# A change to a kernel

A Trainium2 kernel in raw Bass for eight cores. Each change is traced through the code before it is run; then its result is given, and at the end why.

## The inputs

From the reference program:

~~~python
kernel_name = 'mk_sandwich_d1_jaxref_4096_957ae6'
~~~

The reference program's inputs, by name, type and shape, before any split over the cores:

~~~text
L0_attn_u: float32 [4, 4096, 4096]
L0_attn_Lambda_ri: float32 [64, 2]
L0_attn_p_ri: float32 [64, 2]
L0_attn_q_ri: float32 [64, 2]
L0_attn_Vc_ri: float32 [64, 64, 2]
L0_attn_Ct_ri: float32 [1, 64, 2]
L0_attn_Bp: float32 [64, 1]
L0_attn_D: float32 [1]
L0_attn_log_step: float32 [1]
L0_ffn_gate_qweight: int32 [512, 11008]
L0_ffn_gate_scales: float32 [32, 11008]
L0_ffn_gate_qzeros: int32 [32, 1376]
L0_ffn_gate_g_idx: int32 [4096]
L0_ffn_up_qweight: int32 [512, 11008]
L0_ffn_up_scales: float32 [32, 11008]
L0_ffn_up_qzeros: int32 [32, 1376]
L0_ffn_up_g_idx: int32 [4096]
L0_ffn_down_qweight: int32 [1376, 4096]
L0_ffn_down_scales: float32 [86, 4096]
L0_ffn_down_qzeros: int32 [86, 512]
L0_ffn_down_g_idx: int32 [11008]
~~~

## The kernel

This version passes the check below. Parts that the changes do not touch are left out, as marked.

~~~python
import numpy as np
import ml_dtypes
import concourse.bass as bass
import concourse.mybir as mybir
from concourse.bass_utils import run_bass_kernel_spmd
F32 = mybir.dt.float32
BF16 = mybir.dt.bfloat16
U16 = mybir.dt.uint16
AF = mybir.ActivationFunctionType
ALU = mybir.AluOpType
P = 128
D = 4096
TOK = 2048
NT = TOK // P
INTER = 11008
NCH = INTER // P
EPS = 1e-5
NPL = 4
NG = 8
NBANK = 5
GB = [5, 6, 3, 4]
UB = [0, 1, 2, 7]
XSB = 7
NGRP = 22
RING = 4
NMG = 8
NKB = 11
TGW = 16384
UNITS = [(mg, kb) for mg in range(NMG) for kb in range(NKB)]
REM = [(0, 0), (2, 0), (0, 1), (2, 1), (1, 0), (1, 1)]
def inter_order():
    out = []
    for c in range(NCH):
        p = np.arange(P)
        if c < 80:
            kb, r = divmod(c, 8)
            s, h = divmod(r, 2)
            out.append(1024 * kb + 8 * p + 4 * h + s)
        else:
            third, nib = REM[c - 80]
            out.append(10240 + 2 * (128 * third + p) + nib)
    return np.concatenate(out)
def build_program():
    nc = bass.Bass("TRN2", target_bir_lowering=False)
    def dram_in(name, shape, dt):
        return nc.dram_tensor(name, list(shape), dt, kind="ExternalInput")
# ... lines 47 to 57 left out
    zq_h = {m: dram_in("zq" + m, [P, 736], U16) for m in "gu"}
    qd_h = dram_in("qwd", [NMG, NKB, P, 1024], U16)
    sd_h = dram_in("scd", [NCH, D], F32)
    zqd_h = dram_in("zqd", [P, 688], U16)
# ... lines 62 to 64 left out
    out_h = nc.dram_tensor("out", [TOK, D], F32, kind="ExternalOutput")
    x1_h = nc.dram_tensor("x1_scr", [TOK, D], F32, kind="Internal")
    kpad_h = nc.dram_tensor("kpad_scr", [4224], BF16, kind="Internal")
    zc_h = {m: nc.dram_tensor("zc_" + m, [NCH, D], U16, kind="Internal") for m in "gu"}
    zcd_h = nc.dram_tensor("zc_d", [NCH, D], U16, kind="Internal")
    hs_h = nc.dram_tensor("h_scr", [4, P, NCH, 512], BF16, kind="Internal")
    wd_h = nc.dram_tensor("wd_scr", [NMG, P, NCH, 512], BF16, kind="Internal")
    base = (nc.sbuf_base + 31) // 32 * 32
    top = nc.sbuf_top
    def sba(name, shape, dt, at):
        nbytes = int(np.prod(shape[1:])) * mybir.dt.size(dt)
        assert at % 32 == 0 and base + at + nbytes <= top, (name, at, nbytes)
        return nc.alloc_sbuf_tensor_at(name, list(shape), dt, offset=base + at)
    def run(start, end):
        cur = [start]
        def place(name, shape, dt):
            at = (cur[0] + 31) // 32 * 32
            cur[0] = at + int(np.prod(shape[1:])) * mybir.dt.size(dt)
            assert cur[0] <= end, (name, cur[0], end)
            return sba(name, shape, dt, at)
        return place
    XT = 4096
    R0 = XT + 131072
    keep = run(0, XT)
    ident = keep("ident", [P, P], BF16)
    ssm = keep("ssm_s", [P, 12], F32)
# ... lines 91 to 98 left out
    st4 = [keep(f"st4_{i}", [P, 48], F32) for i in range(4)]
    xt = sba("xt", [P, 65536], BF16, XT)
    xps = xt[:].ap[0][0]
    def xt_ap(col, dims):
        return bass.AP(xt[:].tensor, xt[:].offset + col, [[xps, P]] + dims)
    def ubf(c):
        return xt[:, 3 * TGW + c * 512 + 256:3 * TGW + c * 512 + 384]
    def uT(c):
        return xt[:, 3 * TGW + c * 512 + 384:3 * TGW + c * 512 + 512]
    pa = run(XT, XT + 32768)
    tan = pa("tan_s", [P, 2048], F32)
    dd = pa("dd", [P, 2048], F32)
    den = pa("den", [P, 2048], F32)
    rr = pa("rr", [P, 2048], F32)
    pz = run(XT + 32768, XT + 65536)
    zs = {m: pz("zs" + m, [P, 736], U16) for m in "gu"}
    zu = {m: pz("zu" + m, [P, 2752], U16) for m in "gu"}
    zsd = pz("zsd", [P, 688], U16)
    zud = pz("zud", [P, 2752], U16)
    pb = run(XT + 65536, XT + 98304)
    dr = pb("dr", [P, 2048], F32)
    tab128 = pb("tab128_s", [P, 544], F32)
    tab32 = pb("tab32_s", [32, 608], F32)
    vct = pb("vct_s", [64, 256], F32)
    bp = pb("bp_s", [64, 1], F32)
    kk = pb("kk", [P, 256], F32)
    step = pb("step", [P, 1], F32)
    sig = pb("sig", [P, 1], F32)
    nsig = pb("nsig", [P, 1], F32)
    lam = pb("lam", [P, 2], F32)
    l2 = pb("l2", [P, 1], F32)
    sc1 = pb("sc1", [P, 1], F32)
    pr4 = [pb(f"pr{i}", [P, 4], F32) for i in range(4)]
    vab = pb("vab", [P, 8], F32)
    vr2 = pb("vr2", [P, 16], F32)
    vd2 = pb("vd2", [P, 16], F32)
    w1 = pb("w1", [P, 32], F32)
    ta = [pb(f"ta{i}", [P, 32], F32) for i in range(8)]
    nn = pb("nn", [P, 32], F32)
    rn = pb("rn", [P, 32], F32)
    kr = pb("kr", [P, 32], F32)
    ki = pb("ki", [P, 32], F32)
    aa = [pb(f"aa{i}", [P, 32], F32) for i in range(2)]
    m12 = pb("m12", [32, 512], F32)
    ktb = pb("ktb", [32, P], BF16)
    toep = sba("toep", [P, D], BF16, R0)
    xb = [sba(f"xb{i}", [P, D], F32, R0 + 8192 + 16384 * i) for i in range(3)]
    xr = [sba(f"xr{i}", [P, 1024], F32, R0 + 57344 + 4096 * i) for i in range(2)]
    x1n = sba("x1n", [P, D], BF16, R0 + 65536)
    p0 = run(R0, R0 + 8192)
    silu = [p0(f"silu{i}", [P, 512], F32) for i in range(4)]
    p1 = run(R0 + 24576, R0 + 40960)
    p2 = run(R0 + 40960, R0 + 57344)
    p3 = run(R0 + 8192, R0 + 24576)
    wt = {"g": p1("wt_g", [P, D], BF16), "u": p2("wt_u", [P, D], BF16)}
    qw = {"g": [p1("qw_g0", [P, 1024], U16), p3("qw_g1", [P, 1024], U16)],
          "u": [p2("qw_u0", [P, 1024], U16), p3("qw_u1", [P, 1024], U16)]}
    sc = {"g": [p1("sc_g0", [P, 512], F32), p3("sc_g1", [P, 512], F32)],
          "u": [p2("sc_u0", [P, 512], F32), p3("sc_u1", [P, 512], F32)]}
    zz = {"g": [p1("zz_g0", [P, 512], U16), p3("zz_g1", [P, 512], U16)],
          "u": [p1("zz_u0", [P, 512], U16), p3("zz_u1", [P, 512], U16)]}
    t16 = [p1("t16a", [P, 1024], U16), sba("t16b", [P, 1024], U16, R0 + 73728)]
    hT = p3("hT", [P, TOK], BF16)
    qd = p3("qd", [P, 1024], U16)
    p4 = run(R0 + 55296, R0 + 65536)
    sd = p4("sd", [P, 1536], F32)
    zd = p4("zd", [P, 1536], U16)
    wdo = sba("wdo", [P, D], BF16, R0 + 65536)
    hb = sba("hb", [P, NCH * 512], BF16, XT)
    orow = [sba(f"orow{i}", [P, D], F32, at) for i, at in
            enumerate([XT + 88064, XT + 104448, R0 + 8192, R0 + 24576])]
    xrow = [sba("xrow0", [P, D], F32, R0 + 40960), sba("xrow1", [P, D], F32, XT + 120832)]
    ring = [sba(f"ring{i}", [P, 2048], BF16, R0 + 57344 + 4096 * i) for i in range(RING)]
    pbank = [nc.psum_tensor(f"pb{i}", [P, 512], F32).__enter__() for i in range(8)]
    def pbf(i):
        return pbank[i][:].bitcast(BF16)
    def colap(t, off, dims, rows=P):
        a = t[:]
        return bass.AP(a.tensor, a.offset + off, [[a.ap[0][0], rows]] + dims)
    def twice(t, n):
        return colap(t, 0, [[0, 2], [1, n]])
    sems = {}
    for nm in ["d_par", "d_tan", "d_tab", "d_id", "d_z", "d_zst", "d_kp", "d_toep",
               "d_x00", "d_x01", "d_x10", "d_x11", "d_x20", "d_x21",
               "d_xr0", "d_xr1", "d_x1s0", "d_x1s1",
               "d_g0", "d_g1", "d_u0", "d_u1", "d_wl", "d_wst", "d_hst",
               "d_hl0", "d_hl1", "d_hl2", "d_hl3",
               "d_r0", "d_r1", "d_r2", "d_r3", "d_xw0", "d_xw1",
               "d_o0", "d_o1", "d_o2", "d_o3",
               "p_a", "p_u", "p_conv", "p_xs", "p_g", "p_up", "p_d",
               "v_seq", "v_a", "v_vec", "v_rec", "v_z", "v_s1", "v_y", "v_s2", "v_x1", "v_s3",
               "v_wg", "v_wu", "v_wd", "v_h", "v_s4", "v_f",
               "a_seq", "a_a", "a_s1", "a_un", "a_uT", "a_r2", "a_nbx", "a_x1n", "a_xt",
               "a_silu", "a_ev", "a_f"]:
        sems[nm] = nc.alloc_semaphore(name=nm)
    for q in range(NGRP):
        sems[f"d_h{q}"] = nc.alloc_semaphore(name=f"d_h{q}")
    S = type("S", (), sems)
    d_x = [[S.d_x00, S.d_x01], [S.d_x10, S.d_x11], [S.d_x20, S.d_x21]]
    d_xr = [S.d_xr0, S.d_xr1]
    d_x1s = [S.d_x1s0, S.d_x1s1]
    d_w = {"g": [S.d_g0, S.d_g1], "u": [S.d_u0, S.d_u1]}
    d_hl = [S.d_hl0, S.d_hl1, S.d_hl2, S.d_hl3]
    d_r = [S.d_r0, S.d_r1, S.d_r2, S.d_r3]
    d_xw = [S.d_xw0, S.d_xw1]
    d_o = [S.d_o0, S.d_o1, S.d_o2, S.d_o3]
    d_h = [sems[f"d_h{q}"] for q in range(NGRP)]
    v_w = {"g": S.v_wg, "u": S.v_wu}
    p_c = {"g": S.p_g, "u": S.p_up}
    seen = {}
    def W(eng, tag, sem, val):
        if val <= 0 or seen.get((tag, sem.name), 0) >= val:
            return
        seen[(tag, sem.name)] = val
        eng.wait_ge(sem, val)
    def n_g(t, g):
        return NG * t + NG - g
    def tg_outer(m, i):
        return (m == "g" and i == 0) or (m == "u" and i == NCH - 1)
    def n_plane(m, i, s):
        if s == NPL - 1:
            return 7 * i + 7
        return 7 * i + (4 + s if tg_outer(m, i) else 1 + s)
    def n_bank(m, i, tg):
        if tg_outer(m, i) and tg < 3:
            return 7 * i + tg + 1
        return 7 * i + 4 + tg
    def n_wgrp(M, q):
        return 25 * M + (25 if q == NGRP - 1 else q + 1)
    def n_obank(M, tt):
        return 25 * M + 22 + tt
    def extra(i):
        return 1 <= i <= 6
    def units_by(i):
        return min(len(UNITS), i + 1 + min(i, 6))
    blk = nc.Block().__enter__()
    @blk.sync
    def _(sy):
        sy.dma_start(out=ssm[:], in_=sp_h.ap()).then_inc(S.d_par, 16)
        sy.dma_start(out=vct[:], in_=vct_h.ap()).then_inc(S.d_par, 16)
        sy.dma_start(out=bp[:], in_=bp_h.ap()).then_inc(S.d_par, 16)
        for h in range(2):
            sy.dma_start(out=tan[64 * h:64 * h + 64, :],
                         in_=bass.AP(tan_h, 2048 * h, [[0, 64], [1, 2048]])
                         ).then_inc(S.d_tan, 16)
        sy.dma_start(out=tab128[:], in_=tab128_h.ap()).then_inc(S.d_tab, 16)
        sy.dma_start(out=tab32[:], in_=tab32_h.ap()).then_inc(S.d_tab, 16)
        sy.dma_start(out=ident[:], in_=idb_h.ap()).then_inc(S.d_id, 16)
        sy.dma_start(out=bass.AP(kpad_h, 0, [[P, 1], [1, P]]),
                     in_=zero_h.ap()).then_inc(S.d_kp, 16)
        def load_x(t):
            for h in range(2):
                sy.dma_start(out=xb[t % 3][:, 2048 * h:2048 * h + 2048],
                             in_=bass.AP(x_h, t * P * D + 2048 * h, [[D, P], [1, 2048]])
                             ).then_inc(d_x[t % 3][h], 16)
        load_x(0)
# ... lines 255 to 258 left out
        sy.wait_ge(S.v_a, 6)
        sy.dma_start(out=bass.AP(kpad_h, P, [[P, 32], [1, P]]),
                     in_=ktb[:]).then_inc(S.d_kp, 16)
        sy.wait_ge(S.d_kp, 32)
        sy.dma_start(out=toep[:], in_=bass.AP(kpad_h, 1, [[1, P], [1, D]])
                     ).then_inc(S.d_toep, 16)
        load_x(2)
        def load_xr(t, q):
            W(sy, "sy", S.v_x1, 4 * t + q - 1)
            sy.dma_start(out=xr[q % 2][:],
                         in_=bass.AP(x_h, t * P * D + 1024 * q, [[D, P], [1, 1024]])
                         ).then_inc(d_xr[q % 2], 16)
        def store_x1(t, h):
            sy.wait_ge(S.v_x1, 4 * t + 2 * h + 2)
            sy.dma_start(out=bass.AP(x1_h, t * P * D + 2048 * h, [[D, P], [1, 2048]]),
                         in_=xb[t % 3][:, 2048 * h:2048 * h + 2048]
                         ).then_inc(d_x1s[h], 16)
        def load_w(m, i):
            W(sy, "sy", v_w[m], NPL * (i - 1))
            ds = d_w[m][i % 2]
            sy.dma_start(out=qw[m][i % 2][:],
                         in_=bass.AP(qw_h[m], i * P * 1024, [[1024, P], [1, 1024]])
                         ).then_inc(ds, 16)
            sy.dma_start(out=sc[m][i % 2][:],
                         in_=bass.AP(sc_h[m], i * D, [[512, 8], [0, 16], [1, 512]])
                         ).then_inc(ds, 16)
            sy.dma_start(out=zz[m][i % 2][:],
                         in_=bass.AP(zc_h[m], i * D, [[512, 8], [0, 16], [1, 512]])
                         ).then_inc(ds, 16)
        load_xr(0, 0)
        load_xr(0, 1)
        sy.wait_ge(S.v_z, 3)
        for m in "gu":
            sy.dma_start(out=bass.AP(zc_h[m], 0, [[32, P], [D, NCH], [1, 32]]),
                         in_=zu[m][:]).then_inc(S.d_zst, 16)
        sy.dma_start(out=bass.AP(zcd_h, 0, [[2752, P], [1, 2752]]),
                     in_=zud[:]).then_inc(S.d_zst, 16)
        for m_ in range(NT):
# ... lines 297 to 322 left out
        def load_unit(u):
            mg, kb = UNITS[u]
            sy.dma_start(out=qd[:], in_=bass.AP(qd_h, (mg * NKB + kb) * P * 1024,
                                                [[1024, P], [1, 1024]])
                         ).then_inc(S.d_wl, 16)
            if kb < 10:
                at = 8 * kb * D + 512 * mg
                sy.dma_start(out=sd[:, 0:512],
                             in_=bass.AP(sd_h, at, [[D, 8], [0, 16], [1, 512]])
                             ).then_inc(S.d_wl, 16)
                sy.dma_start(out=zd[:, 0:512],
                             in_=bass.AP(zcd_h, at, [[D, 8], [0, 16], [1, 512]])
                             ).then_inc(S.d_wl, 16)
                return
            for k, third in enumerate((0, 2, 1)):
                at = (80 + 2 * third) * D + 512 * mg
                sy.dma_start(out=sd[:, 512 * k:512 * k + 512],
                             in_=bass.AP(sd_h, at, [[D, 2], [0, 64], [1, 512]])
                             ).then_inc(S.d_wl, 16)
                sy.dma_start(out=zd[:, 512 * k:512 * k + 512],
                             in_=bass.AP(zcd_h, at, [[D, 2], [0, 64], [1, 512]])
                             ).then_inc(S.d_wl, 16)
        def store_unit(u):
            mg, kb = UNITS[u]
            n = 8 if kb < 10 else 6
            sy.wait_ge(S.v_wd, NPL * (u + 1))
            sy.dma_start(out=bass.AP(wd_h, mg * P * NCH * 512 + 8 * kb * 512,
                                     [[NCH * 512, P], [1, 512 * n]]),
                         in_=wdo[:, 0:512 * n]).then_inc(S.d_wst, 16)
        def store_h(i):
            sy.wait_ge(S.v_h, 4 * i + 4)
            sy.dma_start(out=bass.AP(hs_h, 512 * i, [[NCH * 512, P], [P * NCH * 512, 4], [1, 512]]),
                         in_=hT[:].rearrange("p (a b) -> p a b", a=4)).then_inc(S.d_hst, 16)
        def load_ring(n):
            M, q = divmod(n, NGRP)
            if n >= RING:
                W(sy, "sy", S.p_d, n_wgrp((n - RING) // NGRP, (n - RING) % NGRP))
            wide = min(4, NCH - 4 * q) * 512
            sy.dma_start(out=ring[n % RING][:, 0:wide],
                         in_=bass.AP(wd_h, (M % NMG) * P * NCH * 512 + q * 2048,
                                     [[NCH * 512, P], [1, wide]])
                         ).then_inc(d_r[n % RING], 16)
        def load_h(b, q):
            wide = min(4, NCH - 4 * q) * 512
            sy.dma_start(out=hb[:, q * 2048:q * 2048 + wide],
                         in_=bass.AP(hs_h, b * P * NCH * 512 + q * 2048,
                                     [[NCH * 512, P], [1, wide]])
                         ).then_inc(d_h[q], 16)
        load_unit(0)
        done = 0
        for i in range(NCH):
            if i + 1 < NCH:
                load_w("g", i + 1)
                load_w("u", i + 1)
            if i > 0:
                store_h(i - 1)
            for u in range(done, units_by(i)):
                store_unit(u)
                if u + 1 < len(UNITS):
                    load_unit(u + 1)
            done = units_by(i)
            if i == NCH - 3:
                sy.wait_ge(S.d_wst, 16 * len(UNITS))
                for n in range(RING):
                    load_ring(n)
        sy.wait_ge(S.d_hst, 16 * (NCH - 1))
        for q in range(NGRP):
            W(sy, "sy", S.p_up, n_bank("u", NCH - 1, q // 8))
            if q == NGRP - 1:
                for tg in range(4):
                    sy.wait_ge(S.v_h, 4 * (NCH - 1) + tg + 1)
                    sy.dma_start(out=bass.AP(hs_h, tg * P * NCH * 512 + 512 * (NCH - 1),
                                             [[NCH * 512, P], [1, 512]]),
                                 in_=hT[:, 512 * tg:512 * tg + 512]).then_inc(d_hl[tg], 16)
                sy.wait_ge(d_hl[0], 16)
            load_h(0, q)
        for tg in range(1, 4):
            sy.wait_ge(d_hl[tg], 16)
        for n in range(RING, 4 * NMG * NGRP):
            load_ring(n)
            b, k = divmod(n - RING, NMG * NGRP)
            if k >= 7 * NGRP and b < 3:
                load_h(b + 1, k - 7 * NGRP)
    @blk.gpsimd
    def _(g):
        for h in range(2):
            g.wait_ge(d_x1s[h], 16 * NT)
        g.wait_ge(S.p_up, 7 * NCH)
        g.wait_ge(S.v_h, 4 * NCH)
        g.wait_ge(S.d_wst, 16 * len(UNITS))
        def load_xrow(j):
            g.dma_start(out=xrow[j % 2][:], in_=bass.AP(x1_h, j * P * D, [[D, P], [1, D]])
                        ).then_inc(d_xw[j % 2], 16)
        load_xrow(0)
        load_xrow(1)
        for j in range(NT):
            for h in range(2):
                g.wait_ge(S.v_f, 2 * j + h + 1)
                g.dma_start(out=bass.AP(out_h, j * P * D + 2048 * h, [[D, P], [1, 2048]]),
                            in_=orow[j % 4][:, 2048 * h:2048 * h + 2048]
                            ).then_inc(d_o[j % 4], 16)
            if j + 2 < NT:
                load_xrow(j + 2)
        for tt in range(4):
            g.wait_ge(d_o[tt], 128)
    @blk.scalar
    def _(sc_):
        seq = 0
        sc_.wait_ge(S.d_par, 48)
        sc_.activation(out=step[:], in_=ssm[:, 10:11], func=AF.Exp).then_inc(S.a_a, 1)
        for p in range(4):
            sc_.wait_ge(S.v_a, 2)
            sc_.activation(out=den[:, 512 * p:512 * p + 512], in_=dd[:, 512 * p:512 * p + 512],
                           func=AF.Square).then_inc(S.a_a, 1)
        def norm_u(t):
            nonlocal seq
            sc_.wait_ge(S.v_s1, t + 1)
            sc_.activation(out=r1[:, t:t + 1], in_=mv1[:, 2 * t + 1:2 * t + 2], func=AF.Ln,
                           bias=eps_t[:, 0:1]).then_inc(S.a_seq, 1)
            seq += 1
            sc_.wait_ge(S.a_seq, seq)
            sc_.activation(out=r1[:, t:t + 1], in_=r1[:, t:t + 1], func=AF.Exp,
                           scale=-0.5).then_inc(S.a_seq, 1)
            seq += 1
            sc_.wait_ge(S.a_seq, seq)
            sc_.mul(b1[:, t:t + 1], nm1[:, t:t + 1], r1[:, t:t + 1]).then_inc(S.a_seq, 1)
            seq += 1
            sc_.mul(s1[:, t:t + 1], ssm[:, 11:12], r1[:, t:t + 1]).then_inc(S.a_s1, 1)
            sc_.wait_ge(S.a_seq, seq)
            W(sc_, "a", S.p_u, NG * t)
            for h in (1, 0):
                sc_.activation(out=xt_ap(3 * TGW + 383 + 8192 * h, [[512, 16], [-1, 128]]),
                               in_=xb[t % 3][:, 2048 * h:2048 * h + 2048].rearrange(
                                   "p (a b) -> p a b", a=16),
                               func=AF.Identity, scale=r1[:, t:t + 1],
                               bias=b1[:, t:t + 1]).then_inc(S.a_un, 1)
        def copy_u(t, g):
            W(sc_, "a", S.p_u, n_g(t, g))
            if t > 0:
                W(sc_, "a", S.p_conv, n_g(t - 1, g))
            sc_.activation(out=xt_ap(3 * TGW + 4 * g * 512 + 384, [[512, 4], [1, 128]]),
                           in_=pbf(5 + g % 2)[:, 0:512].rearrange("p (a b) -> p a b", a=4),
                           func=AF.Identity).then_inc(S.a_uT, 1)
        def copy_x(t, s):
            sc_.wait_ge(S.p_xs, 4 * t + s + 1)
            W(sc_, "a", S.d_zst, 48)
            if t == NT - 2:
                W(sc_, "a", S.p_u, NG * NT)
            if t == NT - 1:
                W(sc_, "a", S.p_conv, NG * NT)
            sc_.activation(out=xt_ap((t // 4) * TGW + 8 * s * 512 + (t % 4) * 128,
                                     [[512, 8], [1, 128]]),
                           in_=pbf(XSB).rearrange("p (a b) -> p a b", a=8),
                           func=AF.Identity).then_inc(S.a_xt, 1)
        def scale_y(t):
            nonlocal seq
            sc_.wait_ge(S.v_s2, t + 1)
            sc_.activation(out=r2[:, t:t + 1], in_=mv2[:, 2 * t + 1:2 * t + 2], func=AF.Ln,
                           bias=eps_t[:, 0:1]).then_inc(S.a_seq, 1)
            seq += 1
            sc_.wait_ge(S.a_seq, seq)
            sc_.activation(out=r2[:, t:t + 1], in_=r2[:, t:t + 1], func=AF.Exp,
                           scale=-0.5).then_inc(S.a_r2, 1)
            sc_.wait_ge(S.a_r2, t + 1)
            sc_.mul(nbx[:, t:t + 1], nm2[:, t:t + 1], r2[:, t:t + 1]).then_inc(S.a_nbx, 1)
# ... lines 488 to 506 left out
                               bias=b3[:, t:t + 1]).then_inc(S.a_x1n, 1)
        norm_u(0)
        for g in range(NG - 1, -1, -1):
            copy_u(0, g)
        for t in range(NT + 1):
            if t >= 1:
                scale_y(t - 1)
            if t + 1 < NT:
                norm_u(t + 1)
            if t >= 1:
                norm_x1(t - 1)
            more = t + 1 < NT
            if more:
                copy_u(t + 1, 7)
                copy_u(t + 1, 6)
                copy_u(t + 1, 5)
                copy_u(t + 1, 4)
            if t >= 1:
                copy_x(t - 1, 0)
            if more:
                copy_u(t + 1, 3)
            if t >= 1:
                copy_x(t - 1, 1)
            if more:
                copy_u(t + 1, 2)
            if t >= 1:
                copy_x(t - 1, 2)
            if more:
                copy_u(t + 1, 1)
            if t >= 1:
                copy_x(t - 1, 3)
            if more:
                copy_u(t + 1, 0)
        for i in range(NCH):
            for tg in range(4):
                sc_.wait_ge(S.p_g, n_bank("g", i, tg))
                W(sc_, "a", S.v_h, 4 * (i - 1) + tg + 1)
                sc_.activation(out=silu[tg][:], in_=pbank[GB[tg]][:],
                               func=AF.Silu).then_inc(S.a_silu, 1)
        for b in range(4):
            for mg in range(NMG):
                M = b * NMG + mg
                banks = GB if M % 2 == 0 else UB
                for tt in range(4):
                    sc_.wait_ge(S.p_d, n_obank(M, tt))
                    if M == 0:
                        W(sc_, "a", S.p_up, 7 * NCH)
                        for tg in range(4):
                            W(sc_, "a", d_hl[tg], 16)
                    if mg == 0:
                        W(sc_, "a", d_o[tt], 32 * b)
                    sc_.activation(out=orow[tt][:, 512 * mg:512 * mg + 512],
                                   in_=pbank[banks[tt]][:],
                                   func=AF.Identity).then_inc(S.a_ev, 1)
            for tt in range(4):
                j = 4 * b + tt
                sc_.wait_ge(S.v_s4, j + 1)
                sc_.activation(out=r4[:, j:j + 1], in_=mv4[:, 2 * j + 1:2 * j + 2], func=AF.Ln,
                               bias=eps_t[:, 0:1]).then_inc(S.a_seq, 1)
                seq += 1
                sc_.wait_ge(S.a_seq, seq)
                sc_.activation(out=r4[:, j:j + 1], in_=r4[:, j:j + 1], func=AF.Exp,
                               scale=-0.5).then_inc(S.a_seq, 1)
                seq += 1
                sc_.wait_ge(S.a_seq, seq)
                W(sc_, "a", S.a_nbx, j + 1)
                sc_.activation(out=c4[:, j:j + 1], in_=nm4[:, j:j + 1], func=AF.Identity,
                               scale=r4[:, j:j + 1], bias=nbx[:, j:j + 1]).then_inc(S.a_seq, 1)
                seq += 1
                sc_.wait_ge(S.a_seq, seq)
                for h in range(2):
                    half = orow[tt][:, 2048 * h:2048 * h + 2048]
                    sc_.activation(out=half, in_=half, func=AF.Identity,
                                   scale=r4[:, j:j + 1], bias=c4[:, j:j + 1]).then_inc(S.a_f, 1)
    @blk.vector
    def _(v):
        seq = 0
        def self_tick(inst):
            nonlocal seq
            inst.then_inc(S.v_seq, 1)
            seq += 1
        self_tick(v.memset(eps_t[:], EPS))
        self_tick(v.memset(vr2[:], 0.0))
        self_tick(v.memset(vd2[:], 0.0))
        v.wait_ge(S.a_a, 1)
        self_tick(v.tensor_scalar(out=sig[:], in0=step[:], scalar1=0.5, scalar2=None, op0=ALU.mult))
        self_tick(v.tensor_scalar(out=nsig[:], in0=step[:], scalar1=-0.5, scalar2=None, op0=ALU.mult))
        v.wait_ge(S.v_seq, seq)
        v.tensor_scalar(out=lam[:], in0=ssm[:, 0:2], scalar1=sig[:, 0:1], scalar2=None,
                        op0=ALU.mult).then_inc(S.v_a, 1)
        v.wait_ge(S.d_tan, 32)
        v.wait_ge(S.v_a, 1)
        v.tensor_scalar(out=dd[:], in0=tan[:], scalar1=lam[:, 1:2], scalar2=None,
                        op0=ALU.subtract).then_inc(S.v_a, 1)
        self_tick(v.tensor_tensor(out=l2[:], in0=lam[:, 0:1], in1=lam[:, 0:1], op=ALU.mult))
        self_tick(v.tensor_tensor(out=sc1[:], in0=lam[:, 0:1], in1=nsig[:], op=ALU.mult))
        v.wait_ge(S.p_a, 1)
        self_tick(v.tensor_copy(out=ssm[:, 6:8], in_=pbank[1][:, 0:2]))
        l_re = colap(ssm, 2, [[2, 2], [0, 2]])
        l_im = colap(ssm, 3, [[2, 2], [0, 2]])
# ... lines 607 to 609 left out
        def p22(i):
            return colap(pr4[i], 0, [[2, 2], [1, 2]])
# ... lines 612 to 630 left out
        def stats_x(t):
            for h in range(2):
                v.wait_ge(d_x[t % 3][h], 16 * (t // 3 + 1))
                for k in range(4 * h, 4 * h + 4):
                    self_tick(v.bn_stats(out=st1[t % 2][:, 6 * k:6 * k + 6],
                                         in_=xb[t % 3][:, 512 * k:512 * k + 512]))
            v.wait_ge(S.v_seq, seq)
            self_tick(v.bn_aggr(out=mv1[:, 2 * t:2 * t + 2], in_=st1[t % 2][:]))
            v.wait_ge(S.v_seq, seq)
            v.tensor_scalar(out=nm1[:, t:t + 1], in0=mv1[:, 2 * t:2 * t + 1], scalar1=-1.0,
                            scalar2=None, op0=ALU.mult).then_inc(S.v_s1, 1)
# ... lines 642 to 655 left out
        def kc(k):
            return colap(kk, k, [[8, 32]])
# ... lines 658 to 727 left out
        def stats_y(t):
            v.wait_ge(S.v_seq, seq)
            self_tick(v.bn_aggr(out=mv2[:, 2 * t:2 * t + 2], in_=st2[t % 2][:]))
            v.wait_ge(S.v_seq, seq)
            v.tensor_scalar(out=nm2[:, t:t + 1], in0=mv2[:, 2 * t:2 * t + 1], scalar1=-1.0,
                            scalar2=None, op0=ALU.mult).then_inc(S.v_s2, 1)
# ... lines 734 to 749 left out
        def take_y(t):
            v.wait_ge(S.a_s1, t + 1)
            v.wait_ge(S.a_un, 2 * t + 2)
            for g in range(NG - 1, -1, -1):
                n = n_g(t, g)
                cut = xb[t % 3][:, 512 * g:512 * g + 512]
                v.wait_ge(S.p_conv, n)
                v.scalar_tensor_tensor(out=cut, in0=cut, scalar=s1[:, t:t + 1],
                                       in1=pbank[(n - 1) % NBANK][:],
                                       op0=ALU.mult, op1=ALU.add).then_inc(S.v_y, 1)
                v.wait_ge(S.v_y, n)
                self_tick(v.bn_stats(out=st2[t % 2][:, 6 * g:6 * g + 6], in_=cut))
        done_at = (None, 0)
        def unpack_pair(src, s0):
            sem, val = done_at
            for k in range(2):
                if sem is not None:
                    v.wait_ge(sem, val + k)
                self_tick(v.tensor_scalar(out=t16[k][:], in0=src[:], scalar1=4 * (s0 + k),
                                          scalar2=15, op0=ALU.logical_shift_right,
                                          op1=ALU.bitwise_and))
        def pair(t, n=512):
            return t[:, 0:2 * n].rearrange("p (a b) -> p a b", a=2)
# ... lines 773 to 793 left out
        def deq_unit(u):
            nonlocal done_at
            mg, kb = UNITS[u]
            v.wait_ge(S.d_wl, sum(48 if UNITS[x][1] < 10 else 112 for x in range(u + 1)))
            W(v, "v", S.d_wst, 16 * u)
            W(v, "v", S.p_xs, 4 * NT)
            for s0 in (0, 2):
                unpack_pair(qd, s0)
                one = kb == 10 and s0 == 2
                for k in range(2):
                    v.wait_ge(S.v_seq, seq - 1)
                    t_in, t_out = t16[k], t16[k].bitcast(BF16)
                    if one:
                        self_tick(v.tensor_tensor(out=t_out[:, 0:512], in0=t_in[:, 0:512],
                                                  in1=zd[:, 1024:1536], op=ALU.subtract))
                    else:
                        self_tick(v.tensor_tensor(out=pair(t_out), in0=pair(t_in),
                                                  in1=pair(zd) if kb == 10 else twice(zd, 512),
                                                  op=ALU.subtract))
                for k in range(2):
                    v.wait_ge(S.v_seq, seq - 1 + k)
                    t_in = t16[k].bitcast(BF16)
                    if one:
                        at = 2048 + 512 * k
                        v.tensor_tensor(out=wdo[:, at:at + 512], in0=t_in[:, 0:512],
                                        in1=sd[:, 1024:1536], op=ALU.mult).then_inc(S.v_wd, 1)
                    else:
                        at = 1024 * (s0 + k)
                        v.tensor_tensor(
                            out=wdo[:, at:at + 1024].rearrange("p (a b) -> p a b", a=2),
                            in0=pair(t_in), in1=pair(sd) if kb == 10 else twice(sd, 512),
                            op=ALU.mult).then_inc(S.v_wd, 1)
                done_at = (S.v_wd, NPL * u + s0 + 1)
        def make_h(i):
            if i > 0:
                v.wait_ge(S.d_hst, 16 * i)
            for tg in range(4):
                v.wait_ge(S.a_silu, 4 * i + tg + 1)
                v.wait_ge(S.p_up, n_bank("u", i, tg))
                v.tensor_tensor(out=hT[:, 512 * tg:512 * tg + 512], in0=silu[tg][:],
                                in1=pbank[UB[tg]][:], op=ALU.mult).then_inc(S.v_h, 1)
        for t in range(NT + 1):
            if t >= 1:
                stats_y(t - 1)
            if t + 1 < NT:
                stats_x(t + 1)
            if t == 0:
                unpack_z()
            if t >= 1:
                make_x1(t - 1)
            if t == NT - 1:
                deq("g", 0)
            if t < NT:
                take_y(t)
        deq("u", 0)
        done = 0
        for i in range(NCH):
            if i > 0:
                deq("g", i)
                make_h(i - 1)
                deq("u", i)
            for u in range(done, units_by(i)):
                deq_unit(u)
            done = units_by(i)
        make_h(NCH - 1)
        for b in range(4):
            for mg in range(NMG):
                M = b * NMG + mg
                for tt in range(4):
                    v.wait_ge(S.a_ev, 4 * M + tt + 1)
                    self_tick(v.bn_stats(out=st4[tt][:, 6 * mg:6 * mg + 6],
                                         in_=orow[tt][:, 512 * mg:512 * mg + 512]))
            for tt in range(4):
                j = 4 * b + tt
                v.wait_ge(S.v_seq, seq)
                self_tick(v.bn_aggr(out=mv4[:, 2 * j:2 * j + 2], in_=st4[tt][:]))
                v.wait_ge(S.v_seq, seq)
                v.tensor_scalar(out=nm4[:, j:j + 1], in0=mv4[:, 2 * j:2 * j + 1], scalar1=-1.0,
                                scalar2=None, op0=ALU.mult).then_inc(S.v_s4, 1)
            for tt in range(4):
                j = 4 * b + tt
                v.wait_ge(d_xw[j % 2], 16 * (j // 2 + 1))
                for h in range(2):
                    half = orow[tt][:, 2048 * h:2048 * h + 2048]
                    v.wait_ge(S.a_f, 2 * j + h + 1)
                    v.tensor_tensor(out=half, in0=half,
                                    in1=xrow[j % 2][:, 2048 * h:2048 * h + 2048],
                                    op=ALU.add).then_inc(S.v_f, 1)
    @blk.tensor
    def _(te):
        te.wait_ge(S.d_par, 48)
        te.matmul(pbank[1][:, 0:1], vct[:, 0:P], bp[:], start=True, stop=True)
        te.matmul(pbank[1][:, 1:2], vct[:, P:2 * P], bp[:], start=True,
                  stop=True).then_inc(S.p_a, 1)
        te.wait_ge(S.v_vec, 2)
        for p in range(4):
            te.wait_ge(S.v_rec, p + 1)
            for l0 in range(4 * p, 4 * p + 4):
                o = pbank[0][:, 16 * l0:16 * l0 + 16]
                te.matmul(o, rr[:, P * l0:P * l0 + P], vr2[:], start=True, stop=False)
                inst = te.matmul(o, dr[:, P * l0:P * l0 + P], vd2[:], start=False, stop=True)
        inst.then_inc(S.p_a, 1)
        te.wait_ge(S.d_tab, 32)
        te.wait_ge(S.v_a, 4)
        te.matmul(pbank[2][0:32, 0:256], aa[0][:], tab128[:, 32:288], start=True, stop=False)
        te.matmul(pbank[2][0:32, 0:256], aa[1][:], tab128[:, 288:544], start=False,
                  stop=True).then_inc(S.p_a, 1)
        te.wait_ge(S.v_a, 5)
        for k, gk in enumerate((0, 1, 2, 2)):
            inst = te.matmul(pbank[3][0:32, 0:P], tab32[:, 32 * gk:32 * gk + 32],
                             m12[:, P * k:P * k + P], start=(k == 0), stop=(k == 3))
        inst.then_inc(S.p_a, 1)
        te.wait_ge(S.d_id, 16)
        def turn_u(t, g):
            W(te, "p", S.a_un, 2 * t + (1 if g >= 4 else 2))
            W(te, "p", S.a_uT, n_g(t, g) - 2)
            for k in range(4):
                inst = te.transpose(pbf(5 + g % 2)[:, P * k:P * k + P], ubf(4 * g + k), ident[:])
            inst.then_inc(S.p_u, 1)
        def turn_x(t, s):
            W(te, "p", S.a_x1n, 2 * t + 2)
            W(te, "p", S.a_xt, 4 * t + s)
            for k in range(8):
                h, bb = divmod(k, 4)
                at = 1024 * bb + 4 * h + s
                inst = te.transpose(pbf(XSB)[:, P * k:P * k + P], x1n[:, at:at + 1017:8], ident[:])
            inst.then_inc(S.p_xs, 1)
        def conv(t, g):
            n = n_g(t, g)
            bank = pbank[(n - 1) % NBANK]
            W(te, "p", S.v_y, n - NBANK)
            for c in range(4 * g - 1, -1, -1):
                W(te, "p", S.a_uT, n_g(t, c // 4))
                te.matmul(bank[:], uT(c), toep[:, P * (4 * g - c):P * (4 * g - c) + 512],
                          start=(c == 4 * g - 1), stop=False)
            for k in range(4):
                W(te, "p", S.a_uT, n_g(t, g))
                inst = te.matmul(bank[:, P * k:512], uT(4 * g + k), toep[:, 0:512 - P * k],
                                 start=(g == 0 and k == 0), stop=(k == 3))
            inst.then_inc(S.p_conv, 1)
        for g in range(NG - 1, -1, -1):
            turn_u(0, g)
        te.wait_ge(S.d_toep, 16)
        for t in range(NT):
# ... lines 938 to 948 left out
            for g in (3, 2, 1, 0):
                conv(t, g)
                if more and g > 0:
                    turn_u(t + 1, g + 1)
                if t >= 1 and g > 0:
                    turn_x(t - 1, 3 - g)
            if more:
# ... lines 956 to 960 left out
        def mm(m, i, s, c, tg):
            bank = pbank[(GB if m == "g" else UB)[tg]]
            return te.matmul(bank[:], wt[m][:, P * c:P * c + P],
                             xt[:, TGW * tg + 512 * c:TGW * tg + 512 * c + 512],
                             start=(c == 0), stop=(c == 31))
        def product(m, i):
            free, gone = (S.a_silu, 4 * (i - 1)) if m == "g" else (S.v_h, 4 * (i - 1))
            for c in range(32):
                W(te, "p", v_w[m], NPL * i + c // 8 + 1)
                for tg in range(4):
                    if c == 0 and i > 0:
                        W(te, "p", free, gone + tg + 1)
                    inst = mm(m, i, c // 8, c, tg)
                    if c == 31 or (c % 8 == 7 and tg == 3):
                        inst.then_inc(p_c[m], 1)
        def product_by_bank(m, i, tg):
            if i > 0:
                W(te, "p", S.a_silu if m == "g" else S.v_h, 4 * (i - 1) + tg + 1)
            for c in range(32):
                W(te, "p", v_w[m], NPL * i + c // 8 + 1)
                inst = mm(m, i, c // 8, c, tg)
                if c == 31 or (c % 8 == 7 and tg == 3):
                    inst.then_inc(p_c[m], 1)
        te.wait_ge(S.v_y, NG * NT)
# ... lines 985 to 999 left out
        for b in range(4):
            for mg in range(NMG):
                M = b * NMG + mg
                banks = GB if M % 2 == 0 else UB
                for q in range(NGRP):
                    te.wait_ge(d_r[n % RING], 16 * (n // RING + 1))
                    if mg == 0:
                        te.wait_ge(d_h[q], 16 * (b + 1))
                    cs = range(4 * q, min(4 * q + 4, NCH))
                    for c in cs:
                        for tt in range(4):
                            if c == 0:
                                if M == 0:
                                    W(te, "p", S.a_silu, 4 * NCH)
                                elif M == 1:
                                    W(te, "p", S.v_h, 4 * NCH)
                                else:
                                    W(te, "p", S.a_ev, 4 * (M - 2) + tt + 1)
                            inst = te.matmul(
                                pbank[banks[tt]][:],
                                hb[:, 512 * c + P * tt:512 * c + P * tt + P],
                                ring[n % RING][:, 512 * (c % 4):512 * (c % 4) + 512],
                                start=(c == 0), stop=(c == NCH - 1))
                            if c == NCH - 1 or (c == cs[-1] and tt == 3):
                                inst.then_inc(S.p_d, 1)
                    n += 1
    blk.__exit__(None, None, None)
    return nc
def tables():
    k = np.arange(2048)
    l0p, l1 = np.divmod(k, 128)
    tan = np.zeros((2, 2048), np.float64)
    for h in range(2):
# ... lines 1033 to 1050 left out
_NC_CACHE = {}
def layout_gate(qweight, scales, qzeros, order):
    q = np.ascontiguousarray(qweight[:, order]).view(np.uint16)
    q = q.reshape(4, P, NCH, P, 2).transpose(2, 1, 4, 0, 3)
    s = scales[:, order].reshape(4, 8, NCH, P).transpose(2, 1, 0, 3)
    main = np.ascontiguousarray(qzeros[:, 0:1280]).view(np.uint16)
    main = main.reshape(4, 8, 10, 4, 32, 2).transpose(1, 0, 3, 2, 5, 4).reshape(P, 20, 32)
    tail = np.ascontiguousarray(qzeros[:, 1280:1376]).view(np.uint8)
    tail = tail.reshape(4, 8, 3, 4, 32).transpose(1, 0, 3, 2, 4).reshape(P, 3, 32)
    tail = tail[:, [0, 2, 1], :].astype(np.uint16)
    z = np.concatenate([main, tail], axis=1)
    return (np.ascontiguousarray(q).reshape(NCH, P, 1024),
            np.ascontiguousarray(s).reshape(NCH, D), np.ascontiguousarray(z).reshape(P, 736))
def layout_down(qweight, qzeros):
    main = np.ascontiguousarray(qweight[0:1280]).view(np.uint16)
    main = main.reshape(10, P, NMG, 512, 2).transpose(2, 0, 1, 4, 3)
    tail = np.ascontiguousarray(qweight[1280:1376]).view(np.uint8).reshape(96, D, 4)
    tail = np.ascontiguousarray(tail.transpose(0, 2, 1)).reshape(3, P, NMG, 512)
    low = np.ascontiguousarray(np.stack([tail[0], tail[1]], axis=-1)).view(np.uint16)[..., 0]
    high = tail[2].astype(np.uint16)
    tail = np.stack([low, high], axis=2).transpose(1, 0, 2, 3)[:, None]
    q = np.concatenate([main, tail], axis=1)
    z = np.ascontiguousarray(qzeros).view(np.uint16)
    return np.ascontiguousarray(q).reshape(NMG, NKB, P, 1024), z.reshape(P, 688)
def kernel(**inputs):
    n = 8
# ... lines 1077 to 1081 left out
    def arr(name, dt, shape):
        return np.ascontiguousarray(np.asarray(inputs[name]).reshape(shape), dt)
# ... lines 1084 to 1116 left out
~~~

## The check

Each version is built for the chip and then run in the instruction-level simulator with its race detector on. The run must end, and the outputs must be finite and agree with the reference within bounds. A version can fail by a data race, a semaphore race, a deadlock, NaN or inf, wrong values, a read of memory that it has not written, or a refusal by the build. The simulator fills memory that was never written with NaN and refuses most reads of bytes that still belong to an earlier tile.

## Change 1, to the kernel above

~~~diff
--- before.py
+++ after.py
@@ -168,6 +168,7 @@
     orow = [sba(f"orow{i}", [P, D], F32, at) for i, at in
             enumerate([XT + 88064, XT + 104448, R0 + 8192, R0 + 24576])]
     xrow = [sba("xrow0", [P, D], F32, R0 + 40960), sba("xrow1", [P, D], F32, XT + 120832)]
+    xlast = [sba(f"xlast{i}", [P, D], F32, XT + 16384 * i) for i in range(2)]
     ring = [sba(f"ring{i}", [P, 2048], BF16, R0 + 57344 + 4096 * i) for i in range(RING)]
     pbank = [nc.psum_tensor(f"pb{i}", [P, 512], F32).__enter__() for i in range(8)]
     def pbf(i):
@@ -183,8 +184,7 @@
                "d_xr0", "d_xr1", "d_x1s0", "d_x1s1",
                "d_g0", "d_g1", "d_u0", "d_u1", "d_wl", "d_wst", "d_hst",
                "d_hl0", "d_hl1", "d_hl2", "d_hl3",
-               "d_r0", "d_r1", "d_r2", "d_r3", "d_xw0", "d_xw1",
-               "d_o0", "d_o1", "d_o2", "d_o3",
+               "d_r0", "d_r1", "d_r2", "d_r3", "d_xw0", "d_xw1", "d_xe0", "d_xe1",
                "p_a", "p_u", "p_conv", "p_xs", "p_g", "p_up", "p_d",
                "v_seq", "v_a", "v_vec", "v_rec", "v_z", "v_s1", "v_y", "v_s2", "v_x1", "v_s3",
                "v_wg", "v_wu", "v_wd", "v_h", "v_s4", "v_f",
@@ -193,6 +193,9 @@
         sems[nm] = nc.alloc_semaphore(name=nm)
     for q in range(NGRP):
         sems[f"d_h{q}"] = nc.alloc_semaphore(name=f"d_h{q}")
+    for tt in range(4):
+        for q in range(4):
+            sems[f"d_o{tt}_{q}"] = nc.alloc_semaphore(name=f"d_o{tt}_{q}")
     S = type("S", (), sems)
     d_x = [[S.d_x00, S.d_x01], [S.d_x10, S.d_x11], [S.d_x20, S.d_x21]]
     d_xr = [S.d_xr0, S.d_xr1]
@@ -201,7 +204,8 @@
     d_hl = [S.d_hl0, S.d_hl1, S.d_hl2, S.d_hl3]
     d_r = [S.d_r0, S.d_r1, S.d_r2, S.d_r3]
     d_xw = [S.d_xw0, S.d_xw1]
-    d_o = [S.d_o0, S.d_o1, S.d_o2, S.d_o3]
+    d_xe = [S.d_xe0, S.d_xe1]
+    d_o = [[sems[f"d_o{tt}_{q}"] for q in range(4)] for tt in range(4)]
     d_h = [sems[f"d_h{q}"] for q in range(NGRP)]
     v_w = {"g": S.v_wg, "u": S.v_wu}
     p_c = {"g": S.p_g, "u": S.p_up}
@@ -398,11 +402,14 @@
             load_h(0, q)
         for tg in range(1, 4):
             sy.wait_ge(d_hl[tg], 16)
+        nh = 0
         for n in range(RING, 4 * NMG * NGRP):
             load_ring(n)
-            b, k = divmod(n - RING, NMG * NGRP)
-            if k >= 7 * NGRP and b < 3:
-                load_h(b + 1, k - 7 * NGRP)
+            b, k = divmod(n - RING + NGRP, NMG * NGRP)
+            if 1 <= b <= 3 and k <= 2 * NGRP:
+                while nh < min(NGRP * b, NGRP * (b - 1) + 2 * (k + 1) // 3):
+                    load_h(b, nh % NGRP)
+                    nh += 1
     @blk.gpsimd
     def _(g):
         for h in range(2):
@@ -413,18 +420,34 @@
         def load_xrow(j):
             g.dma_start(out=xrow[j % 2][:], in_=bass.AP(x1_h, j * P * D, [[D, P], [1, D]])
                         ).then_inc(d_xw[j % 2], 16)
+        def store_out(j, q):
+            g.wait_ge(S.v_f, 2 * j + q // 2 + 1)
+            g.dma_start(out=bass.AP(out_h, j * P * D + 1024 * q, [[D, P], [1, 1024]]),
+                        in_=orow[j % 4][:, 1024 * q:1024 * q + 1024]
+                        ).then_inc(d_o[j % 4][q], 16)
         load_xrow(0)
         load_xrow(1)
-        for j in range(NT):
-            for h in range(2):
-                g.wait_ge(S.v_f, 2 * j + h + 1)
-                g.dma_start(out=bass.AP(out_h, j * P * D + 2048 * h, [[D, P], [1, 2048]]),
-                            in_=orow[j % 4][:, 2048 * h:2048 * h + 2048]
-                            ).then_inc(d_o[j % 4], 16)
-            if j + 2 < NT:
-                load_xrow(j + 2)
+        for b in range(3):
+            for tt in range(2):
+                g.wait_ge(S.v_f, 2 * (4 * b + tt) + 2)
+                load_xrow(4 * b + tt + 2)
+            for q in range(4):
+                for tt in range(4):
+                    g.wait_ge(S.p_d, n_wgrp(NMG * (b + 1) + q, 3 + 4 * tt))
+                    store_out(4 * b + tt, q)
+                if q == 1:
+                    load_xrow(4 * b + 4)
+                    load_xrow(4 * b + 5)
+        g.wait_ge(S.p_d, n_wgrp(4 * NMG - 1, 7))
+        for k in range(2):
+            g.dma_start(out=xlast[k][:], in_=bass.AP(x1_h, (14 + k) * P * D, [[D, P], [1, D]])
+                        ).then_inc(d_xe[k], 16)
         for tt in range(4):
-            g.wait_ge(d_o[tt], 128)
+            for q in range(4):
+                store_out(12 + tt, q)
+        for tt in range(4):
+            for q in range(4):
+                g.wait_ge(d_o[tt][q], 64)
     @blk.scalar
     def _(sc_):
         seq = 0
@@ -553,8 +576,8 @@
                         W(sc_, "a", S.p_up, 7 * NCH)
                         for tg in range(4):
                             W(sc_, "a", d_hl[tg], 16)
-                    if mg == 0:
-                        W(sc_, "a", d_o[tt], 32 * b)
+                    if mg % 2 == 0:
+                        W(sc_, "a", d_o[tt][mg // 2], 16 * b)
                     sc_.activation(out=orow[tt][:, 512 * mg:512 * mg + 512],
                                    in_=pbank[banks[tt]][:],
                                    func=AF.Identity).then_inc(S.a_ev, 1)
@@ -872,12 +895,17 @@
                                 scalar2=None, op0=ALU.mult).then_inc(S.v_s4, 1)
             for tt in range(4):
                 j = 4 * b + tt
-                v.wait_ge(d_xw[j % 2], 16 * (j // 2 + 1))
+                if j < 14:
+                    row = xrow[j % 2]
+                    v.wait_ge(d_xw[j % 2], 16 * (j // 2 + 1))
+                else:
+                    row = xlast[j - 14]
+                    v.wait_ge(d_xe[j - 14], 16)
                 for h in range(2):
                     half = orow[tt][:, 2048 * h:2048 * h + 2048]
                     v.wait_ge(S.a_f, 2 * j + h + 1)
                     v.tensor_tensor(out=half, in0=half,
-                                    in1=xrow[j % 2][:, 2048 * h:2048 * h + 2048],
+                                    in1=row[:, 2048 * h:2048 * h + 2048],
                                     op=ALU.add).then_inc(S.v_f, 1)
     @blk.tensor
     def _(te):
~~~

### Trace

1. Hunks in order.
 - `xlast0/1`: new SBUF names at XT+0 and XT+16384, [P, 4096] F32 each, on top of `hb`.
 - Semaphores: `d_xe0/1` are added; `d_o0..3` become sixteen `d_o{tt}_{q}`.
 - Sync: the `load_h` schedule changes (`nh`, shifted `divmod`).
 - GpSimd: new `store_out` by quarter rows, new `load_xrow` placing, `p_d` gates, `xlast` loads, final waits at 64.
 - ScalarE: the `d_o` wait comes at each even `mg`.
 - VectorE: rows 14 and 15 add from `xlast`.

2. Are there enough semaphores? The printed list now holds 72 names: 37 `d_`, 7 `p_`, 16 `v_`, 12 `a_`. With 22 `d_h` and 16 `d_o` that is 110. The Trainium skill's overview gives 256 per NeuronCore, of which some are reserved; this fits.

3. `load_h` on sync. With e = n-4+22, b and k come from `divmod(e, 176)`. The first trip n=4 gives e=22, b=0, and nothing loads. At n=158, e=176, b=1, k=0: the limit is 2*1//3=0. At k=1 the limit is 1, so `load_h(1,0)`. At k=2 it is 2, so chunk 1. At k=32 it is 66//3=22, so chunk 21 is done. For b=2 and b=3, `nh` goes on from 22 and 44. The last n=703 gives e=721, b=4, which is excluded.
 - Is chunk q of `hb` overwritten too early? For k<22, `load_ring(n)` has just waited `n_wgrp(8b-1, k)`, and the chunk issued has q < 2(k+1)/3, so q ≤ k. The PE's last read of that chunk by block b-1 is group q of M=8b-1. The `p_d` increment rides on the matmul itself, and matmuls complete in order. Covered.
 - Can the PE starve? Chunk 21 needs k=32, which is group 10 of M=8b; the PE needs chunk 21 only at group 21. Chunk 0 needs k=1, well before M=8b. No cycle.

4. `p_d` counts. Groups 0 to 20 give one increment each and group 21 gives four, 25 per M. So `n_wgrp(M,q)` = 25M+q+1 is the end of group q. The gates use groups 3, 7, 11, 15, all below 21.

5. `xlast` over `hb`. An `hb` chunk is 2048 bf16 = 4096 bytes, so `xlast0` covers chunks 0 to 3 and `xlast1` chunks 4 to 7, XT+0 to XT+32768. `g.wait_ge(S.p_d, n_wgrp(4 * NMG - 1, 7))` is 25*31+8=783: group 7 of the last M is finished, and nothing loads `hb` after block 3. The PE had waited `d_h[q]` at 64 before those reads, so the earlier DMA writes are ordered too. VectorE waits `d_xe` at 16 before its read. This place holds.

6. `orow` reuse. At block b, `mg=0` waits `d_o[tt][0]` at 16b; columns 0 to 1023 are filled by mg 0 and 1, quarter 0. mg 2, 4 and 6 wait quarters 1, 2 and 3. Each semaphore gets one 16 per block, total 64, matching the last waits. `store_out` waits `v_f` 2j+q//2+1, which is the add covering that quarter.
 - Does the delayed store lock the pipeline? Quarter 0 waits for group 15 of M=8(b+1). The PE there needs only the evacuations of M-2=8b+6. Quarter 1 needs M=8b+9, which needs evacuations of 8b+7. Quarter 2 needs 8b+10, which needs evacuations of 8b+8, and these need quarter 0 stored. Quarter 3 needs 8b+11, hence evacuations of 8b+9, again after quarter 0. The chain advances.

7. `xrow` loads: 0, 1, then for b=0 rows 2, 3, 4, 5; b=1 rows 6 to 9; b=2 rows 10 to 13. VectorE's counts 16*(j//2+1) match, row 13 giving 112 on `d_xw1`.
 - First pair: `g.wait_ge(S.v_f, 2 * (4 * b + tt) + 2)` before `load_xrow(4b+tt+2)`. For b=0, row 0 is fully added at `v_f`=2 and row 1 at 4. Both halves are consumed before slots 0 and 1 are refilled.
 - Second pair: the loads come under `if q == 1`, after the four stores of quarter 1. The largest `v_f` waited by then is for tt=3, q=1: 2*(4b+3)+1//2+1. Since 1//2=0, this is 8b+7. For b=0 it is 7.

8. Which adds does 7 cover? Row 2 ends at 6, so `xrow[0]` is free for `load_xrow(4)`. Row 3 has its first half at 7 and its second half at 8. The add numbered 8 reads `in1=row[:, 2048 * h:2048 * h + 2048]` with h=1, row = `xrow[1]`. `load_xrow(5)` writes the whole of `xrow[1]`. Does some other wait before that DMA carry count 8?
 - The `p_d` gate is `n_wgrp(9, 15)`. The PE at M=9 waits `a_ev` 4*7+tt+1, evacuations of M=7, which ScalarE issues before its final scaling of block 0. It waits `d_r` and, for M=8, `d_h`; those come from sync loads gated by `p_d` alone. None depends on `v_f` or on VectorE's last add.
 - ScalarE's evacuation of M=8 waits `d_o`, but the PE needs that only at M=10.
 - The removed loop waited `v_f` 2j+2 for both halves before `load_xrow(j+2)`; that wait was what covered this slot.
 So nothing orders add 8's read of `xrow[1]` columns 2048 to 4095 against the DMA of row 5. In time the gate is likely to fall well after, but engines synchronise only through semaphores, as the Trainium skill's architecture page says. The same holds at b=1 (v_f 15, not 16) and b=2 (23, not 24).

9. Semaphore side: the wait on `d_xw1` for row 3 comes before add 7, so the next increment is ordered after that wait. The first loads and `x1_h` reads stay behind the unchanged `d_x1s` waits. No operand is new to its engine; the adds stay SBUF with SBUF from partition 0.

10. Weighing. Space, `load_h`, `xlast`, counts and progress all close. One place stays open: `load_xrow(4b+5)` against the second-half add of row 4b+3, present in each of three blocks and independent of schedule for a detector that follows semaphore order. The forecast is a data race in `xrow1`; the remaining doubt is whether real time separation hides it.

Verdict before the run: it fails with a data race (chance of passing: 9 in 100).

### Result

The version failed with a data race.

~~~text
RaceCondition: Single-core race (core 0)
WRITE(xrow1_158) without proper synchronization with prior op READ(xrow1_158) which is DVE instruction #4270, but this WRITE is only synchronized with DVE instructions through #4269. The current op is SDMA packets on SWDGE queue 0 (qPoolDynamic) engines 0,1,2,3,4,5,6,7,8,9,10,11,12,13,14,15 (#13 on engine 0).
Prior Instruction I-15784 : DVE TensorTensor out=[dt.float32@orow3_156_set+2048:[[4096, 128], [1, 2048]]] in=[dt.float32@orow3_156_set+2048:[[4096, 128], [1, 2048]], dt.float32@xrow1_158_set+2048:[[4096, 128], [1, 2048]]] op=AluOpType.add  update:S[v_f]++1
Current Instruction I-3332 :  PL DMACopy out=[dt.float32@xrow1_158_set:[[4096, 128], [1, 4096]]] in=[dt.float32@x1_scr_set+2621440:[[4096, 128], [1, 4096]]] queue=qPoolDynamic mode=Copy oob_is_err=True cce_op=AluOpType.bypass single_packet=False ant_dge_precooked=False  update:S[d_xw1]+=16
~~~

## Trying a fix

Step 8 found it. The write is row 5 into `xrow1`: the offset 2621440 is 5*128*4096. The prior read is row 3's second-half add, count 8, one past the 7 that GpSimd waited for. A repair must wait for 8b+8 before `load_xrow(4 * b + 5)`; row 4b+4 needs only 8b+6.

~~~diff
--- before.py
+++ after.py
@@ -438,4 +438,5 @@
                 if q == 1:
                     load_xrow(4 * b + 4)
+                    g.wait_ge(S.v_f, 8 * b + 8)
                     load_xrow(4 * b + 5)
         g.wait_ge(S.p_d, n_wgrp(4 * NMG - 1, 7))
~~~

Counts 8, 16 and 24 cover both halves of rows 3, 7 and 11, so each refill of `xrow1` follows its last read. The new wait can always end: those adds need rows already loaded and ScalarE's scaling of block b, which comes before any evacuation of block b+1 and so needs no later store. No space or semaphore total changes. What remains is a fault that the early stop hid in the `xlast`, `load_h` or quarter-store parts, whose counts all close. Chance of passing: 91 in 100.

The patched version passed the check.

The pass confirms that a wait for 8b+8 before `load_xrow(4 * b + 5)` closes the reported pair (the patched version was not run on a chip), and it shows no fault hidden behind it. This cures the fault. It gives up the start of that one refill ahead of the last add, and keeps the quarter stores, both reloads under `if q == 1` and `xlast`. No other printed reload needs the same mending.

## Why change 1 failed

A reload of a slot that another engine reads may be issued only after a wait that covers the last read of its slot. Before the change, both half-row stores of row j waited on `v_f`, up to 2j+2, ahead of `load_xrow(j + 2)`. Quarter stores up to `q == 1` reach only the first half-row add. On a chip nothing enforces the missing order either, since engines synchronise only through semaphores; the `p_d` gate may fall after the add in time, but it does not order the two (not run).

The trace in hindsight. Steps 7 and 8 decided it, and both hold: step 7 computed count 7 for b = 0, and step 8 set it against row 3's second add at 8 and checked that the `p_d` gate carries no later `v_f`.

The total of 110 semaphores in step 2 holds on a recount.

The pass of the patched version settles the doubts on `load_h`, `xlast`, `orow` reuse and progress as far as this check goes.

To carry over. When a store is split finer than the compute step that signals it, recount the largest semaphore value its waits reach before a buffer reload placed among them: here quarter 1 proves only the first half-row add.
